# A change to a kernel

A Trainium2 kernel in raw Bass. Each change is traced through the code before it is run; then its result is given, and at the end why.

## The inputs

From the reference program:

~~~python
kernel_name = 'mk_xattn_ffn_d4_seqx_r4_f731e7'
~~~

The reference program's inputs, by name, type and shape:

~~~text
x: float32 [2, 1024, 256]
ctx_1024: float32 [2, 64, 256]
itok_BxS_8_8191: int32 [2, 1024]
itok_BxS2_1_8191: int32 [2, 64]
mask_BxSxS2_if1: int32 [2, 1024, 64]
L0_xattn_w_cq: float32 [256]
L0_xattn_b_cq: float32 []
L0_xattn_w_c: float32 [256]
L0_xattn_b_c: float32 []
L0_xattn_w_q: float32 [256]
L0_xattn_b_q: float32 []
L0_xattn_W_l: float32 [256, 1024]
L0_xattn_b_l: float32 [256]
L0_ffn_wqkv: float32 [2, 256, 1536]
L0_ffn_q_scale: float32 [2, 64]
L0_ffn_k_scale: float32 [2, 64]
L0_ffn_wo: float32 [2, 512, 256]
L0_ffn_ln_g: float32 [2, 256]
L0_ffn_ln_b: float32 [2, 256]
L0_ffn_w1: float32 [2, 256, 1364]
L0_ffn_b1: float32 [2, 1364]
L0_ffn_w2: float32 [2, 682, 256]
L0_ffn_b2: float32 [2, 256]
L1_ffn_w_router: float32 [8, 256]
L1_ffn_w_gate: float32 [512, 256]
L1_ffn_w_down: float32 [8, 256, 512]
L2_xattn_w_q: float32 [256, 256]
L2_xattn_b_q: float32 [256]
L2_xattn_w_k: float32 [256, 256]
L2_xattn_b_k: float32 [256]
L2_xattn_w_v: float32 [256, 256]
L2_xattn_b_v: float32 [256]
L2_xattn_w_o: float32 [256, 256]
L2_xattn_b_o: float32 [256]
L2_ffn_clip_x: float32 [1]
L2_ffn_clip_down: float32 [1]
L2_ffn_w_gate: float32 [704, 256]
L2_ffn_w_up: float32 [704, 256]
L2_ffn_w_down: float32 [256, 704]
L3_xattn_W_q: float32 [256, 256]
L3_xattn_W_k: float32 [256, 256]
L3_xattn_W_v: float32 [256, 256]
L3_xattn_W_o: float32 [256, 256]
L3_ffn_gate_w: float32 [256, 8]
L3_ffn_w1: float32 [8, 256, 512]
L3_ffn_w2: float32 [8, 512, 256]
~~~

## The kernel

This version passes the check below. Parts that the changes do not touch are left out, as marked.

~~~python
from contextlib import ExitStack
import numpy as np
import concourse.bass as bass
from concourse import mybir
ALU = mybir.AluOpType
ACT = mybir.ActivationFunctionType
AX = mybir.AxisListType
F32 = mybir.dt.float32
BF16 = mybir.dt.bfloat16
I32 = mybir.dt.int32
U32 = mybir.dt.uint32
P = 128
BATCH, SEQ, D = 2, 1024, 256
CTX = 64
DCH = D // P
TILES = SEQ // P
ALL_TILES = BATCH * TILES
EPS = 1e-5
MASKED = -1e30
LIFT = 16
class Signal:
    def __init__(self, sem):
        self.sem, self.base, self.per = sem, LIFT, 0
    def each(self, per):
        assert per <= LIFT
        self.per = per
    def at(self, turn, k=1):
        return turn * self.per + (self.base + k)
    def before(self, turn, k=1):
        return turn * self.per + (self.base + k - self.per)
    def close(self, turns=1):
        self.base += self.per * turns
class Chain:
    def __init__(self, sem):
        self.sem = sem
    def begin(self, engine):
        self.engine, self.n = engine, 0
        engine.sem_clear(self.sem)
    def link(self, instruction):
        self.n += 1
        instruction.then_inc(self.sem, 1)
        self.engine.wait_ge(self.sem, self.n)
# ... lines 43 to 48 left out
def flat(ap):
    return ap.rearrange("p a b -> p (a b)")
# ... lines 51 to 63 left out
        self.probs_ready = new("probs_ready")
        self.probsT_psum = new("probsT_psum")
        self.probsT_ready = new("probsT_ready")
        self.mix_psum = new("mix_psum")
        self.mix_ready = new("mix_ready")
        self.mixT_psum = new("mixT_psum")
        self.mixT_ready = new("mixT_ready")
        self.out_psum = new("out_psum")
        self.x_done = new("x_done")
# ... lines 73 to 87 left out
        self.kT_ready = new("kT_ready")
# ... lines 89 to 125 left out
        self.bias_added = new("bias_added")
# ... lines 127 to 135 left out
        self.scaled = new("scaled")
# ... lines 137 to 140 left out
def build(nc, dram, out):
    with ExitStack() as ctx:
        def sem(name):
            return ctx.enter_context(nc.semaphore(name))
        e = Env(nc, dram, out)
        sb = lambda name, shape, dt=F32: ctx.enter_context(nc.sbuf_tensor(name, shape, dt))
        e.psum = ctx.enter_context(nc.psum_tensor("banks", [P, 8, 512], F32))
        e.ps = [e.psum[:, i, :] for i in range(8)]
# ... lines 149 to 151 left out
        e.ident = sb("ident", [P, P])
# ... lines 153 to 155 left out
        e.ctxT = sb("ctxT", [P, DCH, BATCH, CTX])
        e.ctxT2 = sb("ctxT2", [P, DCH, BATCH, 2, CTX])
        e.ctx_tok = sb("ctx_tok", [P, BATCH, D])
# ... lines 159 to 168 left out
        e.chain = {n: Chain(sem(f"{n}_order")) for n in ("dve", "act", "pool", "pe")}
# ... lines 170 to 193 left out
def begin(per, *signals):
    for n in signals:
        n.each(per)
def end(turns, *signals):
    for n in signals:
        n.close(turns)
def stats_dve(e, v, it, b):
    s, dve, row = e.s, e.chain["dve"], tile_of(e.x, it, b)
# ... lines 202 to 224 left out
    both = in_group(e.mean_var, g)
# ... lines 226 to 241 left out
    for ch in range(DCH):
        mm = pe.transpose(e.ps[bank][:, ch * P:(ch + 1) * P], e.cs[:, b, ch * P:(ch + 1) * P], e.ident[:])
    mm.then_inc(s.cT_psum.sem, 1)
def copy_cT(e, act, it, b, bank, used):
# ... lines 246 to 248 left out
    e.nc.scalar.copy(flat(e.cT[:, b, :, :]), e.ps[bank][:, 0:D]).then_inc(s.cT_ready.sem, 1)
def turned_maximum_pe(e, pe, per_partition, one_row, n, bank):
    s = e.s
    pe.wait_ge(s.max_ready.sem, s.max_ready.at(0, 1))
    pe.transpose(e.ps[bank][0:n, 0:P], per_partition, e.ident[:]).then_inc(s.maxima_turned.sem, 1)
    pe.wait_ge(s.maximum_spread.sem, s.maximum_spread.at(0))
    pe.transpose(e.ps[bank][:, P:P + n], one_row, e.ident[0:n, 0:n]).then_inc(s.allreduce.sem, 1)
# ... lines 256 to 263 left out
        self.it, self.b, self.k = it, b, b + 1
        self.n = it * BATCH + b if isinstance(it, int) else None
def pipeline(engine, order, turns, width, item, first, step, cuts=None, wait=None, depth=3):
# ... lines 267 to 285 left out
def turns_of_tiles(engine, order, first, step, depth=3):
    pipeline(engine, order, TILES, 1, lambda it, n: it, first, step, depth=depth)
def tiles(engine, order, first, step, depth=3):
    pipeline(engine, order, TILES, BATCH, Tile, first, step, depth=depth)
# ... lines 290 to 294 left out
        for to, of in ahead.given:
# ... lines 296 to 298 left out
        sb = memory(e, ctx, "l0_ffn_in")
# ... lines 300 to 318 left out
class L0Xattn(Ahead):
    def __init__(self, e, ctx):
        sb = memory(e, ctx, "l0_xattn_in")
        self.w_l = sb("w_l", [P, 8, D])
# ... lines 323 to 325 left out
        super().__init__(e, "l0_xattn", ((e.ident, "ident"), (e.ctxT, "ctxT"), (self.wcol, "L0_w3"), (self.b3, "L0_b3")))
# ... lines 327 to 350 left out
def l0_xattn(e, given, x_loaded, ffn):
    nc, s, d, ps = e.nc, e.s, e.dram, e.ps
    with ExitStack() as ctx:
        sb = memory(e, ctx, "l0_xattn")
        w_l, wcol, b3, b_l = given.w_l, given.wcol, given.b3, given.b_l
# ... lines 356 to 358 left out
        c_all = sb("c_all", [P, ALL_TILES, D])
        cT_all, w_c = ffn.y, ffn.w_c
        nmax = sb("nmax", [P, ALL_TILES])
        a = sb("a", [P, 2, CTX])
# ... lines 363 to 370 stand in the diff
        ngtop = sb("ngtop", [P, BATCH])
        b_att = sb("b_att", [P, ALL_TILES])
        b_att_sum = sb("b_att_sum", [P, BATCH])
        rden = sb("rden", [P, BATCH])
        q2c = sb("q2c", [P, BATCH, DCH])
        weighted = sb("weighted", [P, D])
        dve, act, pool = (e.chain[n] for n in ("dve", "act", "pool"))
# ... lines 378 to 388 stand in the diff
            @block.sync
            def _(sp):
                sp.dma_start(b_l[:], d["L0_b_l"].broadcast_to((P, D))).then_inc(e.loaded, 16)
                load(e, sp, (e.ctx_tok, "ctx_tok"), (w_l, "L0_W_l"), (e.ctxT2, "ctxT2"))
# ... lines 393 to 397 left out
            def _(pe):
                def queries():
                    pe.wait_ge(given.loaded, given.all)
                    for ch in range(DCH):
                        mm = pe.matmul(ps[OUT][0:1, 0:BATCH * CTX], wcol[:, ch, 2:3], e.ctxT[:, ch, :, :],
                                       start=ch == 0, stop=ch == DCH - 1)
                    mm.then_inc(s.prep_psum.sem, 1)
                def transposes(it):
                    pe.wait_ge(s.c_ready.sem, s.c_ready.at(it))
                    pe.wait_ge(s.cT_ready.sem, s.cT_ready.before(it))
                    for b in range(BATCH):
                        for ch in range(DCH):
                            mm = pe.transpose(ps[C_BANK][:, (b * DCH + ch) * P:(b * DCH + ch + 1) * P], e.cs[:, b, ch * P:(ch + 1) * P], e.ident[:])
                    mm.then_inc(s.cT_psum.sem, 1)
                def scores(it):
                    pe.wait_ge(s.cT_ready.sem, s.cT_ready.at(it))
                    pe.wait_ge(s.probs_ready.sem, s.probs_ready.before(it, 2))
                    pe.matmul(ps[SCORES][:, 0:BATCH * CTX], e.ones[:], q_bias[:], start=True, stop=False, skip_group_check=True)
                    for b in range(BATCH):
                        own = slice(b * CTX, (b + 1) * CTX)
                        for ch in range(DCH):
                            mm = pe.matmul(ps[SCORES][:, own], e.cT[:, b, ch, :], qcat[:, ch, b, :], start=False, stop=ch == DCH - 1,
# ... lines 420 to 428 stand in the diff
                    for b in range(BATCH):
# ... lines 430 to 451 stand in the diff
                    transposes(one)
                    pe.wait_ge(s.prep_ready.sem, s.prep_ready.at(0))
                    pe.wait_ge(s.ones_set.sem, s.ones_set.at(0))
                    scores(one)
                    transposes(two)
                    probs_transposed(one)
                    scores(two)
# ... lines 459 to 476 stand in the diff
                    act_.wait_ge(s.cT_psum.sem, s.cT_psum.at(it))
                    act_.wait_ge(s.scores_psum.sem, s.scores_psum.before(it))
                    act_.wait_ge(s.cT_kept.sem, s.cT_kept.before(it))
                    nc.scalar.copy(e.cT[:].rearrange("p b c n -> p (b c n)"), ps[C_BANK]).then_inc(s.cT_ready.sem, 1)
                def exp(it):
                    act_.wait_ge(s.max_ready.sem, s.max_ready.at(it))
                    act_.wait_ge(s.probsT_psum.sem, s.probsT_psum.before(it))
                    for b in range(BATCH):
                        nc.scalar.activation(a[:, b, :], ps[SCORES][:, b * CTX:(b + 1) * CTX], ACT.Exp,
                                             bias=nmax[:, bass.ds(it + b * TILES, 1)],
# ... lines 487 to 499 stand in the diff
                    exp(one)
# ... lines 501 to 515 stand in the diff
                    v.wait_ge(s.cT_psum.sem, s.cT_psum.before(it))
                    v.wait_ge(s.c_kept.sem, s.c_kept.before(it))
                    for b in range(BATCH):
                        k = it + b * TILES
                        c = v.tensor_scalar(e.cs[:, b, :], tile_of(e.x, it, b), flat(e.mean_var[:, bass.ds(k, 1), 0:1]),
                                            e.rstd[:, bass.ds(k, 1)], ALU.subtract, ALU.mult)
                    c.then_inc(s.c_ready.sem, 1)
                def maxima(it):
                    v.wait_ge(s.scores_psum.sem, s.scores_psum.at(it))
# ... lines 525 to 547 stand in the diff
                def queries():
                    v.wait_ge(given.loaded, given.all)
                    for ch in range(DCH):
                        v.tensor_scalar(qcat[:, ch, :, :], e.ctxT[:, ch, :, :], wcol[:, ch, 0:1],
# ... lines 552 to 555 left out
                    v.tensor_scalar(q_bias[0:1, :], ps[OUT][0:1, 0:BATCH * CTX], b_sum[0:1, 0:1], None, ALU.add)\
                     .then_inc(s.prep_ready.sem, 1)
                    v.tensor_copy(e.ident_bf[:], e.ident[:])
                def first(one, two, three):
                    v.memset(e.zero_eps[:, 0:1], 0.0)
                    dve.link(v.memset(e.zero_eps[:, 1:2], EPS))
                    stats(0)
                    queries()
                    v.wait_ge(s.ln_rstd.sem, s.ln_rstd.at(0, 1))
                    normal(one)
                    stats(1)
# ... lines 567 to 572 stand in the diff
                    maxima(two)
# ... lines 574 to 579 stand in the diff
                        normal(four)
# ... lines 581 to 587 stand in the diff
                p.memset(e.ones[:], 1.0).then_inc(s.ones_set.sem, 1)
                pool.link(p.memset(e.neg_half[:], -0.5))
                group_stats_pool(e, p, 0)
                for it in range(TILES):
                    p.wait_ge(s.c_ready.sem, s.c_ready.at(it))
                    p.tensor_copy(pair_of(c_all[:], it), e.cs[:]).then_inc(s.c_kept.sem, 1)
# ... lines 594 to 596 left out
                        p.wait_ge(e.loaded, e.loads)
                    p.wait_ge(s.cT_ready.sem, s.cT_ready.at(it))
                    p.tensor_copy(pair_of(cT_all[:], it), e.cT[:].rearrange("p b c n -> p b (c n)")).then_inc(s.cT_kept.sem, 1)
# ... lines 600 to 605 stand in the diff
            n.each(1)
        s.sums_psum.each(2)
        SPREAD = 32
        PARTS_OF_SUM = P // SPREAD
        with nc.Block(no_gpsimd_drain=True) as block:
            @block.vector
            def _(v):
# ... lines 613 to 618 left out
                v.tensor_copy(weighted[:], ps[1][:, 0:D]).then_inc(s.mix_ready.sem, 1)
                dve.link(v.reciprocal(rden[:], ps[0][:, 0:BATCH]))
# ... lines 621 to 623 left out
                for b in range(BATCH):
                    for ch in range(DCH):
                        v.scalar_tensor_tensor(w_c[:, b, ch, :], w_l[:, 6 + ch, :], q2c[:, b, ch:ch + 1],
                                               w_l[:, ch, :], ALU.mult, ALU.add)
            @block.scalar
            def _(act_):
# ... lines 630 to 633 left out
                ex.then_inc(s.probs_ready.sem, 1)
# ... lines 635 to 644 left out
            def _(pe):
                pe.wait_ge(s.cT_kept.sem, s.cT_kept.base)
                turned_maximum_pe(e, pe, top[:], gtop_row[:], BATCH, 2)
                pe.wait_ge(s.probs_ready.sem, s.probs_ready.at(0))
                pe.matmul(ps[0][:, 0:BATCH], e.ones[:], b_att_sum[:], start=True, stop=True)
                each = ALL_TILES // PARTS_OF_SUM
# ... lines 651 to 656 left out
                pe.wait_ge(s.mix_ready.sem, s.mix_ready.at(0))
                for ch in range(DCH):
                    for b in range(BATCH):
                        own = slice(b * P // BATCH, (b + 1) * P // BATCH)
# ... lines 661 to 665 left out
HEADS, DH = 8, 64
# ... lines 667 to 678 left out
    for at, first, n in ((0, 0, FULL), (FULL, HID, FULL), (2 * FULL, FULL, LAST), (2 * FULL + GATES_AT, HID + FULL, LAST)):
# ... lines 680 to 689 left out
class AttentionEnd:
# ... lines 691 to 705 left out
    def add(self, v, t):
        e, dve, own = self.e, self.e.chain["dve"], self.e.x[:, t::TILES, :]
# ... lines 708 to 715 left out
        v.tensor_tensor(e.mean_var[:, t::TILES, :], e.mean_var[:, t::TILES, :],
                        e.zero_eps[:].unsqueeze(1).broadcast_to((P, BATCH, 2)), ALU.add).then_inc(self.added.sem, 1)
# ... lines 718 to 721 left out
    def end(self):
        end(TILES, self.in_psum, self.added, self.rstd_ready)
def l0_ffn(e, ffn):
    nc, s, d, ps = e.nc, e.s, e.dram, e.psum
    dve, act, pool = (e.chain[n] for n in ("dve", "act", "pool"))
    with ExitStack() as ctx:
        sb = memory(e, ctx, "l0_ffn")
# ... lines 729 to 772 left out
        scaled = s.ln_rstd.base
        begin(4, s.ln_var, s.ln_rstd)
        begin(4 * FPAIRS, s.hid_psum, s.gate_ready, s.ff_ready)
        before = AttentionEnd(e, ffn)
# ... lines 777 to 784 left out
        SCORES, RDEN_T, MIXED, OUT, SHIFTED, H2_T = 2, 2, 3, 4, 4, 5
# ... lines 786 to 813 left out
        with nc.Block(no_gpsimd_drain=True) as block:
# ... lines 815 to 823 left out
            def _(p):
# ... lines 825 to 838 left out
                def widened(m):
                    p.wait_ge(s.rden_ready.sem, s.rden_ready.at(m.turn, m.k))
                    p.wait_ge(s.mixT_psum.sem, s.mixT_psum.at(m.turn, m.k - 1))
                    p.tensor_tensor(rden_wide[:].rearrange("p (h x) -> p h x", x=DH), rden[:, m.b, :].unsqueeze(2).broadcast_to((P, HEADS, DH)),
                                    e.ones[:, 0:1].unsqueeze(2).broadcast_to((P, HEADS, DH)), ALU.mult).then_inc(s.rden_wide.sem, 1)
# ... lines 844 to 870 left out
                def step(old, now, new, after):
                    if now:
                        widened(now)
                    if new:
                        norms(new)
                    if now:
                        shift_rstd(now)
                    if new:
                        q_norms(new)
                    if now:
                        bias_y1(now)
                    if old and old.closes and old.q > 0:
                        rstd_of(old.i, old.q - 1)
                    if old and old.closes and old.q == 3:
                        rstd_of(old.i, 3)
                layers(p, pool, lambda layer: None, opening, step)
            @block.tensor
            def _(pe):
# ... lines 889 to 911 left out
                def scores(m):
                    pe.wait_ge(s.qT_ready.sem, s.qT_ready.at(m.turn, m.k))
                    pe.wait_ge(s.kT_ready.sem, s.kT_ready.at(m.turn, m.k))
                    for g in range(2):
                        if g == 1:
                            pe.wait_ge(s.h2T_ready.sem, s.h2T_ready.at(m.turn, m.k - 1))
                        for half in range(2):
                            for n in range(2):
                                own, j = slice(n * DH, (n + 1) * DH), 2 * g + half
                                mm = pe.matmul(ps[:, SCORES + 2 * g + n, half * 2 * P:(half + 1) * 2 * P], qT[own, m.b, j, :],
                                               flat(kT[own, m.b, j, :, :]), start=True, stop=True, skip_group_check=True)
                                if half == 1:
                                    mm.then_inc(s.scores_psum.sem, 1)
                def probs_transposed(m):
                    for j in range(4):
                        pe.wait_ge(s.probs_ready.sem, s.probs_ready.at(m.turn, 4 * (m.k - 1) + j + 1))
# ... lines 928 to 931 left out
                def mixed(m):
# ... lines 933 to 936 left out
                    mm.then_inc(s.mixT_psum.sem, 1)
# ... lines 938 to 946 left out
                def attention_out(m):
                    pe.wait_ge(s.mix_ready.sem, s.mix_ready.at(m.turn, m.k))
# ... lines 949 to 951 left out
                    mm.then_inc(s.out_psum.sem, 1)
# ... lines 953 to 962 left out
                def ffn_up(m, pair):
# ... lines 964 to 970 left out
                    for j in (2 * pair, 2 * pair + 1):
                        for n in range(1 if j == FCH - 1 else 2):
                            at, to = n * FULL + j * P if j < FCH - 1 else 2 * FULL, (2 * (j % 2) + n) * P
                            for ch in range(DCH):
                                mm = pe.matmul(ps[:, HIDDEN[pair], to:to + P], w1[:, ch, at:at + P],
                                               h2T[:, ch, m.b, :], start=(j % 2, n, ch) == (0, 0, 0), stop=ch == DCH - 1,
                                               skip_group_check=True)
# ... lines 978 to 1054 left out
            def _(a):
# ... lines 1056 to 1066 left out
                def copy_hT(m):
# ... lines 1068 to 1073 left out
                    nc.scalar.copy(hT[:, m.b, 1 - m.odd, 1, 0:1], ps[:, Y_T, D - 1:D]).then_inc(s.hT_ready.sem, 1)
# ... lines 1075 to 1079 left out
                def copy_v(m):
                    a.wait_ge(s.v_psum.sem, s.v_psum.at(m.turn, m.k))
                    a.wait_ge(s.mixed_psum.sem, s.mixed_psum.at(m.turn, m.k - 2))
                    nc.scalar.copy(vv[:, m.b, m.odd, :], ps[:, V, :]).then_inc(s.v_ready.sem, 1)
                def copy_qT(m):
                    a.wait_ge(s.qkT_psum.sem, s.qkT_psum.at(m.turn, m.k))
                    a.wait_ge(s.scores_psum.sem, s.scores_psum.at(m.turn, 4 * (m.k - 2)))
                    nc.scalar.copy(flat(qT[:, m.b, :, :]), ps[:, Q_T, :]).then_inc(s.qT_ready.sem, 1)
                def probs(m):
                    for slot in range(HEADS):
# ... lines 1090 to 1093 left out
                        if slot % 2:
                            ex.then_inc(s.probs_ready.sem, 1)
                def copy_pT(m):
                    for j in range(2, 4):
                        a.wait_ge(s.probsT_psum.sem, s.probsT_psum.at(m.turn, 4 * (m.k - 1) + j + 1))
                        nc.scalar.copy(flat(pT[:, m.b, 4 * j:4 * j + 4, :]), ps[:, SCORES + j, :]).then_inc(s.pT_act.sem, 1)
                def copy_rdenT(m):
                    a.wait_ge(s.mixT_psum.sem, s.mixT_psum.at(m.turn, m.k))
                    a.wait_ge(s.mix_ready.sem, s.mix_ready.at(m.turn, m.k - 1))
                    nc.scalar.copy(flat(rdenT[:]), ps[:, RDEN_T, :]).then_inc(s.mixT_ready.sem, 1)
# ... lines 1104 to 1157 left out
            def _(v):
# ... lines 1159 to 1205 left out
                def copy_kT(m):
                    v.wait_ge(s.qkT_psum.sem, s.qkT_psum.at(m.turn, m.k))
                    v.wait_ge(s.scores_psum.sem, s.scores_psum.at(m.turn, 4 * (m.k - 2)))
                    v.tensor_copy(kT[:, m.b, :, m.odd, :], ps[:, K_T, :].rearrange("p (j n) -> p j n", j=4))\
                     .then_inc(s.kT_ready.sem, 1)
                def maxima(m):
# ... lines 1212 to 1216 left out
                    scaled = dve.mark(score_scale(0))
                    if m.q == 0:
                        scaled = dve.mark(v.tensor_copy(mask_now[:], flat(mask_even[:, bass.ds(m.i, 1), :])))
                    mask = mask32[:, 2, :] if m.odd else mask_now[:]
                    for j in range(4):
# ... lines 1222 to 1224 left out
                        scaled = after
# ... lines 1226 to 1266 left out
                def gated(m, pair):
# ... lines 1268 to 1270 left out
                    for j in (2 * pair, 2 * pair + 1):
                        col, of = 2 * DCH + j, 2 * (j % 2) * P
                        own = units(j)
# ... lines 1274 to 1369 left out
    for to, of in pairs:
# ... lines 1371 to 1375 left out
def l1_xattn(e, *following):
    nc, s, ps = e.nc, e.s, e.ps
    dve = e.chain["dve"]
    with ExitStack() as ctx:
        sb = memory(e, ctx, "l1_xattn")
# ... lines 1381 to 1384 left out
        rec = sb("a_rec", [P, BATCH])
        nmax = sb("nmax", [P, BATCH])
        aT = sb("aT", [P, P])
        two = (s.c_ready, s.cT_psum, s.cT_ready, s.scores_psum, s.max_ready, s.probs_ready, s.mix_psum, s.mix_ready, s.ln_var, s.ln_rstd)
        begin(2, *two)
        begin(1, s.probsT_psum, s.probsT_ready, s.mask_ready)
        with nc.Block(no_gpsimd_drain=True) as block:
# ... lines 1392 to 1396 left out
            def _(pe):
# ... lines 1398 to 1401 left out
                def scores(it):
                    for b in range(BATCH):
                        pe.wait_ge(s.cT_ready.sem, s.cT_ready.at(it, b + 1))
                        pe.wait_ge(s.probs_ready.sem, s.probs_ready.before(it, b + 1))
                        pe.matmul(ps[2 + b][:, 0:BATCH * CTX], e.ident_bf[:], mask[:, bass.ds(it, 1), :].broadcast_to((P, BATCH, CTX)),
                                  start=True, stop=False)
                        for ch in range(DCH):
                            mm = pe.matmul(ps[2 + b][:, 0:BATCH * CTX], e.cT[:, b, ch, :], flat(e.ctxT[:, ch, :, :]), start=False, stop=ch == DCH - 1)
                        mm.then_inc(s.scores_psum.sem, 1)
# ... lines 1411 to 1414 left out
                def mix(it):
                    pe.wait_ge(s.probsT_ready.sem, s.probsT_ready.at(it))
                    for b in range(BATCH):
                        own = slice(b * CTX, (b + 1) * CTX)
# ... lines 1419 to 1421 left out
                def first(new, after):
                    transposes(new)
                    scores(new)
                    transposes(after)
                def step(now, new, after):
                    probs_transposed(now)
                    if new is not None:
                        scores(new)
                    mix(now)
                    if after is not None:
                        transposes(after)
                turns_of_tiles(pe, e.chain["pe"], first, step)
            @block.scalar
            def _(act_):
                def copy(it):
                    for b in range(BATCH):
                        copy_cT(e, act_, it, b, b, s.scores_psum)
# ... lines 1439 to 1449 left out
                def first(new, after):
                    copy(new)
                    exp(new)
                    copy(after)
                def step(now, new, after):
                    copy_aT(now)
                    if new is not None:
                        exp(new)
                    if after is not None:
                        copy(after)
# ... lines 1460 to 1486 left out
                def first(new, after):
                    v.wait_ge(s.ln_rstd.sem, s.ln_rstd.base)
                    normal(new)
                    normal(after)
                    maxima(new)
                def step(now, new, after):
                    reciprocals(now)
                    if new is not None:
                        maxima(new)
                    if after is not None:
                        normal(after)
                    add(now)
# ... lines 1499 to 1511 left out
ITEMS = ALL_TILES * CHOICES
# ... lines 1513 to 1520 left out
    at = np.cumsum([0] + [len(r) for r in rows])
# ... lines 1522 to 1524 left out
        sb = memory(e, ctx, stage + "_in")
# ... lines 1526 to 1534 left out
class Plan:
    def __init__(self, e, ctx, stage, n_tiles, row_width):
        sb = memory(e, ctx, stage)
        self.c_all = sb("c_all", [P, ALL_TILES, D])
# ... lines 1539 to 1544 left out
        self.pairs = e.nc.dram_tensor(f"{stage}_pairs", (P * ITEMS, D), F32).ap()
# ... lines 1546 to 1548 left out
def route(e, ctx, stage, given, plan, n_tiles, w_gate=None, spare=None):
    nc, s, ps = e.nc, e.s, e.ps
    dve = e.chain["dve"]
    sb = memory(e, ctx, stage)
# ... lines 1553 to 1557 left out
    c_all, weights, rows = plan.c_all, plan.weights, plan.rows
# ... lines 1559 to 1604 left out
    with nc.Block(no_gpsimd_drain=True) as block:
# ... lines 1606 to 1627 left out
        def _(pe):
# ... lines 1629 to 1638 left out
            def logits(g):
                pe.wait_ge(s.cT_ready.sem, s.cT_ready.at(0, g + 1))
                for t in (2 * g, 2 * g + 1):
                    for ch in range(DCH):
                        mm = pe.matmul(ps[LOGITS][:, t * E8:t * E8 + P], cT[:, t, ch, :], given.router[:, ch, :], start=ch == 0, stop=ch == DCH - 1,
                                       skip_group_check=True)
# ... lines 1645 to 1683 left out
        def _(v):
# ... lines 1685 to 1772 left out
            for half in range(2):
                own = slice(half * ITEMS // 2, (half + 1) * ITEMS // 2)
# ... lines 1775 to 1792 left out
QCH = -(-QI // P)
# ... lines 1794 to 1798 left out
GU_PIECES = 4
class L2Ffn:
    def __init__(self, e, ctx):
        sb = memory(e, ctx, "l2_ffn_kept")
# ... lines 1803 to 1812 left out
        sb = memory(e, ctx, "l2_ffn_raw")
# ... lines 1814 to 1817 left out
class Quantiser:
    BANK = 6
    def __init__(self, e, ctx, ffn, raw):
        sb = memory(e, ctx, "l2_ffn_weights")
# ... lines 1822 to 1827 left out
    def begin(self):
        s = self.e.s
        begin(1, s.probs_ready, s.ones_set, s.inv_ready, s.scaled, s.clipped, s.prep_ready, s.prep_psum, s.up_w_ready)
    def end(self):
        s = self.e.s
        end(1, s.probs_ready, s.ones_set, s.inv_ready)
        end(PIECES, s.scaled, s.clipped, s.prep_ready, s.prep_psum, s.up_w_ready)
    def of_piece(self, k, gu, d):
        if k < GU_PIECES:
            own = slice(k * 2 * QCH // GU_PIECES, (k + 1) * 2 * QCH // GU_PIECES)
# ... lines 1838 to 1855 left out
        for ch in range(DCH):
# ... lines 1857 to 1870 left out
        of = self.of_piece(k, raw.w_gu, raw.w_d)
        first = k * 2 * QCH // GU_PIECES if k < GU_PIECES else 2 * QCH + k - GU_PIECES
# ... lines 1873 to 1877 left out
        of = self.of_piece(k, self.raw.w_gu, self.raw.w_d)
# ... lines 1879 to 1886 left out
        e, s, ps = self.e, self.e.s, self.e.ps
# ... lines 1888 to 1904 left out
        e, s, ps, ffn = self.e, self.e.s, self.e.ps, self.ffn
        v.wait_ge(s.prep_psum.sem, s.prep_psum.at(k))
        banks = e.psum[:, self.BANK:self.BANK + 2, :].rearrange("p a n -> p (a n)")
# ... lines 1908 to 1916 left out
def shared_hidden_experts(e, ctx, stage, plan, w_down, quantiser, diag):
    nc, s, ps = e.nc, e.s, e.ps
# ... lines 1919 to 1922 left out
    OUT = 3
    SCALED_FROM, CLIPPED_FROM, TURNED_FROM = 1, 4, 11
    DIAGONAL_AT, OF_ONE = (0, 1, 2, 3, 18, 19, 20, 21), ITEMS // 8
# ... lines 1926 to 1928 left out
    with nc.Block(no_gpsimd_drain=True) as block:
# ... lines 1930 to 1968 left out
        def _(v):
            dve.begin(v)
            quantiser.scales(v, dve)
            for t in range(n_tiles):
# ... lines 1973 to 1979 left out
                if t in DIAGONAL_AT:
                    at = DIAGONAL_AT.index(t) * OF_ONE
                    own = slice(at, at + OF_ONE)
# ... lines 1983 to 1999 left out
def own_experts(e, ctx, stage, plan, n_tiles, up_weight, down_weight):
    nc, s, ps = e.nc, e.s, e.ps
    dve = e.chain["dve"]
    sb = memory(e, ctx, stage)
    turns = n_tiles // WIDTH
    c_all, rows, pairs, expert_of, token, to_pair = plan.c_all, plan.rows, plan.pairs, plan.expert_of, plan.token, plan.to_pair
    row = sb("row", [P, WIDTH, D])
# ... lines 2007 to 2009 left out
    per = DCH * MOE_HID // D
# ... lines 2011 to 2013 left out
    three = (s.row_copied, s.rowT_psum, s.rowT_ready, s.up_psum, s.upT_ready, s.down_psum, s.y_copied, s.up_w_ready, s.y_free)
# ... lines 2015 to 2070 left out
            def first(new, after):
                row_transposed(new)
                row_transposed(after)
                up_product(new)
            def step(now, new, after):
                if new:
                    up_product(new)
                if after:
                    row_transposed(after)
                down_product(now)
# ... lines 2081 to 2095 left out
            def first(new, after):
                copy_rowT(new)
                copy_rowT(after)
                silu(new)
            def step(now, new, after):
                if new:
                    silu(new)
                if after:
                    copy_rowT(after)
                copy_y(now)
# ... lines 2106 to 2116 left out
            def first(new, after):
                copy_weights(new)
                copy_weights(after)
                copy_row(new)
                copy_row(after)
            def step(now, new, after):
                if after:
                    copy_row(after)
                    copy_weights(after)
# ... lines 2126 to 2129 left out
    nc, s, ps = e.nc, e.s, e.ps
# ... lines 2131 to 2234 left out
PARTS = 3
XH, XD = 16, 16
class Xattn(Ahead):
    def __init__(self, e, ctx, name, biased, before=None):
        sb = memory(e, ctx, name + "in")
# ... lines 2240 to 2258 left out
def cross_attention(e, name, biased, sink, given, *following):
    nc, s, ps = e.nc, e.s, e.ps
    dve, pool = e.chain["dve"], e.chain["pool"]
    with ExitStack() as ctx:
        sb = memory(e, ctx, name)
# ... lines 2264 to 2276 left out
        rec = sb("rec", [P, BATCH, XH])
# ... lines 2278 to 2297 left out
        two = (s.c_ready, s.cT_psum, s.cT_ready, s.scores_psum, s.max_ready, s.probs_ready, s.rden_ready, s.scaled, s.probsT_psum, s.probsT_ready,
               s.mixT_psum, s.mixT_ready, s.out_psum, s.x_done, s.ln_var, s.ln_rstd,
               s.q_psum, s.q_ready) + ((s.bias_added,) if biased else ())
        begin(1, *once)
        begin(2, s.prep_psum, *two)
        CQ, MO, SCORES, PROBS_T, KEYS, VALUES = 0, 1, 2, 6, 6, 7
# ... lines 2304 to 2397 left out
                def step(behind):
                    behind(queries, 2)
                    behind(projected, 5)
                    behind(probs_transposed, 4)
                    behind(scores, 2)
                    behind(transposed, 1)
                    behind(mix_transposed, 4)
# ... lines 2405 to 2438 left out
                def step(behind):
                    behind(exp, 3)
                    behind(copy_probsT, 4)
                    behind(copy_c, 1)
                    behind(copy_oT, 4)
                    behind(normal, 0)
                    behind(copy_qT, 1)
# ... lines 2446 to 2526 left out
                def step(behind):
                    behind(subtract, 3)
                    behind(stats, 6)
                    behind(add, 5)
                    behind(denominators, 3)
                    behind(maxima, 2)
# ... lines 2533 to 2552 left out
                def step(behind):
                    behind(scale, 3)
                    behind(rstd, 7)
                    if biased:
                        behind(add_bias, 0)
# ... lines 2558 to 2565 left out
    nc, s, ps = e.nc, e.s, e.ps
# ... lines 2567 to 2569 left out
        sb = memory(e, ctx, "l2_ffn")
        w_gu = sb("scratch", [P, 2 * QCH, D])
        amax = sb("amax", [P, ALL_TILES])
        one = sb("one_max", [P, 1])
# ... lines 2574 to 2577 left out
        c_all = sb("c_all", [P, ALL_TILES, D])
# ... lines 2579 to 2626 left out
        def unrolled(engine, order, turns, width, item, first, step, depth):
            order.begin(engine)
            items = [item(n // width, n % width) for n in range(turns * width)] + [None] * depth
            first(*items[0:depth - 1])
            for n in range(turns * width):
                step(*items[n:n + depth])
        def pairs(engine, order, first, step):
            unrolled(engine, order, TILES // 2, 2, Pair, first, step, 3)
        two = (s.scaled, s.clipped, s.c_ready, s.cT_psum, s.cT_ready, s.h_max)
# ... lines 2636 to 2657 left out
                def first(new, after):
                    transposes(new)
                def step(now, new, after):
                    if new:
                        transposes(new)
                    hidden(now)
# ... lines 2664 to 2666 left out
                def copy(m):
                    act_.wait_ge(s.cT_psum.sem, s.cT_psum.at(m.turn, m.k))
                    act_.wait_ge(s.hidden_psum.sem, s.hidden_psum.before(m.turn, QCH * m.k))
                    nc.scalar.copy(xqT[:, m.slot, :, :, :].rearrange("p b c n -> p (b c n)"), ps[m.slot]).then_inc(s.cT_ready.sem, 1)
# ... lines 2671 to 2676 left out
                def first(new, after):
                    copy(new)
                def step(now, new, after):
                    if new:
                        copy(new)
                    gates(now)
# ... lines 2683 to 2699 left out
                def first(new, after):
                    clip(new)
                    clip(after)
                def step(now, new, after):
                    if after:
                        clip(after)
                    product(now)
                    largest(now)
# ... lines 2708 to 2717 left out
                def first(new, after):
                    scale(new)
                    scale(after)
                    rounded(new)
                    rounded(after)
                def step(now, new, after):
                    if after:
                        scale(after)
                        rounded(after)
# ... lines 2727 to 2766 left out
                def first(zero, one, two, three):
                    scale(zero)
                    scale(one)
                    rounded(zero)
                    scale(two)
                    rounded(one)
                    scale(three)
                def step(zero, one, two, three, four):
                    if two:
                        rounded(two)
                    if four:
                        scale(four)
# ... lines 2779 to 2787 left out
                def first(zero, one, two, three):
                    down(zero)
                    down(one)
                def step(zero, one, two, three, four):
                    if two:
                        down(two)
# ... lines 2794 to 2808 left out
                def first(zero, one, two, three):
                    clip(zero)
                    clip(one)
                    scaled_out(zero)
                    clip(two)
                def step(zero, one, two, three, four):
                    if one:
                        scaled_out(one)
                    stats(zero)
                    if three:
                        clip(three)
# ... lines 2820 to 2832 left out
                def first(zero, one, two, three):
                    add(zero)
                def step(zero, one, two, three, four):
                    if one:
                        add(one)
                    rstd(zero)
# ... lines 2839 to 2853 left out
    one = np.float32
# ... lines 2855 to 2860 left out
    both = lambda w: np.stack([w * scale, w / scale], 1)
# ... lines 2862 to 2885 left out
    columns = lambda l: np.concatenate([f["L0_ffn_ln_g"][l], f["L0_ffn_ln_b"][l], padded(f["L0_ffn_b1"][l, :HID]),
                                        padded(f["L0_ffn_b1"][l, HID:])]).reshape(-1, P).T
# ... lines 2888 to 2894 left out
    own, before, none = np.where(k <= q, 0, MASKED), np.where(k >= q, 0, MASKED), np.full((P, P), MASKED)
# ... lines 2896 to 2938 left out
~~~

## The check

Each version is built for the chip and then run in the instruction-level simulator with its race detector on. The run must end, and the outputs must be finite and agree with the reference within bounds. A version can fail by a data race, a semaphore race, a deadlock, NaN or inf, wrong values, a read of memory that it has not written, or a refusal by the build. The simulator fills memory that was never written with NaN and refuses most reads of bytes that still belong to an earlier tile.

## Change 1, to the kernel above

~~~diff
--- before.py
+++ after.py
@@ -363,8 +363,9 @@
         a_sum = sb("a_sum", [P, ALL_TILES])
         a_rec = sb("a_rec", [P, 2])
         aT = sb("aT", [P, P])
-        uv = sb("uv", [P, 2, 2, D])
-        uvT = sb("uvT", [P, 2, 4, P])
+        ctx_w = sb("ctx_w", [P, D])
+        cu = sb("cu", [P, BATCH, D])
+        cuT = sb("cuT", [P, BATCH * DCH, P])
         top = sb("top", [P, BATCH])
         gtop = sb("gtop", [BATCH, 1])
         gtop_row = sb("gtop_row", [BATCH, P])
@@ -378,11 +379,19 @@
         begin(1, s.prep_psum, s.prep_ready, s.ones_set)
         begin(GROUPS, s.ln_var, s.ln_rstd)
         both = (s.c_kept, s.cT_kept, s.c_ready, s.cT_psum, s.cT_ready, s.scores_psum, s.max_ready, s.probsT_psum, s.probsT_ready,
-                s.mix_ready, s.out_psum, s.x_done, s.bias_added)
-        each = (s.probs_ready, s.mix_psum, s.mixT_psum, s.mixT_ready)
+                s.mix_ready, s.out_psum, s.x_done, s.bias_added, s.mixT_psum, s.mixT_ready, s.scaled)
+        each = (s.probs_ready, s.mix_psum)
+        begin(2, s.kT_ready)
         begin(1, *both)
         begin(2, *each)
-        C_BANK, SCORES, MIX, MIX_T, OUT, PROBS_T = 0, 1, 2, 4, 6, 7
+        begin(3, s.mix_psum)
+        C_BANK, SCORES, MIX, MIX_T, OUT, PROBS_T = 0, 1, 2, 4, 5, 7
+        def unrolled(engine, order, first, step):
+            order.begin(engine)
+            each_tile = [*range(TILES), None, None, None]
+            first(*each_tile[0:3])
+            for n in range(TILES):
+                step(*each_tile[n:n + 4])
         e.loads += 16
         pair_of = lambda buf, it: buf.rearrange("p (b t) n -> p b t n", b=BATCH)[:, :, bass.ds(it, 1), :].rearrange("p b t n -> p b (t n)")
         with nc.Block(no_gpsimd_drain=True) as block:
@@ -420,9 +429,13 @@
                                            skip_group_check=True)
                     mm.then_inc(s.scores_psum.sem, 1)
                 def probs_transposed(it):
-                    pe.wait_ge(s.probs_ready.sem, s.probs_ready.at(it, 2))
+                    pe.wait_ge(s.scaled.sem, s.scaled.at(it))
                     pe.wait_ge(s.probsT_ready.sem, s.probsT_ready.before(it))
                     pe.transpose(ps[PROBS_T][:, 0:P], flat(a[:]), e.ident[:]).then_inc(s.probsT_psum.sem, 1)
+                def folded():
+                    for ch in range(DCH):
+                        mm = pe.matmul(ps[MIX_T][:, 0:D], e.ctxT[:, ch, :, :], w_l[:, 2 + ch, :], start=ch == 0, stop=ch == DCH - 1)
+                    mm.then_inc(s.kT_ready.sem, 1)
                 def mix(it):
                     pe.wait_ge(s.probsT_ready.sem, s.probsT_ready.at(it))
                     pe.wait_ge(s.mix_ready.sem, s.mix_ready.before(it))
@@ -430,22 +443,28 @@
                         own = slice(b * CTX, (b + 1) * CTX)
                         pe.matmul(ps[MIX + b][:, 0:D], aT[own, :], e.ctx_tok[own, b, :], start=True, stop=True)\
                           .then_inc(s.mix_psum.sem, 1)
+                def mix_projected(it):
+                    if it >= 2:
+                        pe.wait_ge(s.x_done.sem, s.x_done.at(it - 2))
+                    for b in range(BATCH):
+                        own = slice(b * CTX, (b + 1) * CTX)
+                        mm = pe.matmul(ps[OUT + it % 2][:, b * D:(b + 1) * D], aT[own, :], ctx_w[own, :], start=b == 0, stop=False,
+                                       skip_group_check=True)
+                    mm.then_inc(s.mix_psum.sem, 1)
                 def mix_transposed(it):
                     pe.wait_ge(s.mix_ready.sem, s.mix_ready.at(it))
+                    pe.wait_ge(s.mixT_ready.sem, s.mixT_ready.before(it))
                     for b in range(BATCH):
-                        pe.wait_ge(s.mixT_ready.sem, s.mixT_ready.before(it, b + 1))
-                        for k in range(4):
-                            mm = pe.transpose(ps[MIX_T + b][:, k * P:(k + 1) * P],
-                                              uv[:, b, k // 2, (k % 2) * P:(k % 2 + 1) * P], e.ident[:])
-                        mm.then_inc(s.mixT_psum.sem, 1)
+                        for ch in range(DCH):
+                            k = b * DCH + ch
+                            mm = pe.transpose(ps[MIX_T][:, k * P:(k + 1) * P], cu[:, b, ch * P:(ch + 1) * P], e.ident[:])
+                    mm.then_inc(s.mixT_psum.sem, 1)
                 def project(it):
-                    pe.wait_ge(s.x_done.sem, s.x_done.before(it))
+                    pe.wait_ge(s.mixT_ready.sem, s.mixT_ready.at(it))
                     for b in range(BATCH):
-                        pe.wait_ge(s.mixT_ready.sem, s.mixT_ready.at(it, b + 1))
-                        own = slice(b * D, (b + 1) * D)
-                        for k in range(4):
-                            mm = pe.matmul(ps[OUT][:, own], uvT[:, b, k, :], w_l[:, 2 + k, :], start=(b, k) == (0, 0), stop=k == 3,
-                                           skip_group_check=True)
+                        for ch in range(DCH):
+                            mm = pe.matmul(ps[OUT + it % 2][:, b * D:(b + 1) * D], cuT[:, b * DCH + ch, :], w_l[:, 4 + ch, :], start=False,
+                                           stop=ch == DCH - 1, skip_group_check=True)
                     mm.then_inc(s.out_psum.sem, 1)
                 def first(one, two, three):
                     queries()
@@ -459,18 +478,22 @@
                     transposes(three)
                     pe.wait_ge(e.loaded, e.loads)
                     mix(one)
+                    folded()
+                    pe.wait_ge(s.kT_ready.sem, s.kT_ready.at(0, 2))
+                    mix_projected(one)
                 def step(one, two, three, four):
+                    if three is not None:
+                        scores(three)
                     if two is not None:
                         probs_transposed(two)
-                    if three is not None:
-                        scores(three)
                     mix_transposed(one)
                     if four is not None:
                         transposes(four)
                     if two is not None:
                         mix(two)
+                        mix_projected(two)
                     project(one)
-                turns_of_tiles(pe, e.chain["pe"], first, step, depth=4)
+                unrolled(pe, e.chain["pe"], first, step)
             @block.scalar
             def _(act_):
                 def copy_c(it):
@@ -487,13 +510,15 @@
                                              accum_out=a_sum[:, bass.ds(it + b * TILES, 1)]).then_inc(s.probs_ready.sem, 1)
                 def copy_aT(it):
                     act_.wait_ge(s.probsT_psum.sem, s.probsT_psum.at(it))
-                    act_.wait_ge(s.mix_psum.sem, s.mix_psum.before(it, 2))
+                    act_.wait_ge(s.mix_psum.sem, s.mix_psum.before(it, 3))
                     nc.scalar.copy(aT[:], ps[PROBS_T][:, 0:P]).then_inc(s.probsT_ready.sem, 1)
-                def copy_uvT(it):
+                def copy_ctx_w():
+                    act_.wait_ge(s.kT_ready.sem, s.kT_ready.at(0))
+                    nc.scalar.copy(ctx_w[:], ps[MIX_T][:, 0:D]).then_inc(s.kT_ready.sem, 1)
+                def copy_cuT(it):
                     act_.wait_ge(s.out_psum.sem, s.out_psum.before(it))
-                    for b in range(BATCH):
-                        act_.wait_ge(s.mixT_psum.sem, s.mixT_psum.at(it, b + 1))
-                        nc.scalar.copy(flat(uvT[:, b, :, :]), ps[MIX_T + b][:, :]).then_inc(s.mixT_ready.sem, 1)
+                    act_.wait_ge(s.mixT_psum.sem, s.mixT_psum.at(it))
+                    nc.scalar.copy(flat(cuT[:]), ps[MIX_T]).then_inc(s.mixT_ready.sem, 1)
                 def first(one, two, three):
                     copy_c(one)
                     copy_c(two)
@@ -501,15 +526,16 @@
                     copy_aT(one)
                     copy_c(three)
                     exp(two)
+                    copy_ctx_w()
                 def step(one, two, three, four):
                     if two is not None:
                         copy_aT(two)
-                    copy_uvT(one)
+                    copy_cuT(one)
                     if four is not None:
                         copy_c(four)
                     if three is not None:
                         exp(three)
-                turns_of_tiles(act_, act, first, step, depth=4)
+                unrolled(act_, act, first, step)
             @block.vector
             def _(v):
                 def normal(it):
@@ -525,23 +551,21 @@
                     v.tensor_reduce(nmax[:].rearrange("p (b t) -> p b t", b=BATCH)[:, :, bass.ds(it, 1)],
                                     ps[SCORES][:, 0:BATCH * CTX].rearrange("p (b n) -> p b n", b=BATCH), AX.X, ALU.max, negate=True)\
                      .then_inc(s.max_ready.sem, 1)
+                def divide(it):
+                    v.wait_ge(s.probs_ready.sem, s.probs_ready.at(it, 2))
+                    dve.link(v.reciprocal(a_rec[:].unsqueeze(2), a_sum[:].rearrange("p (b t) -> p b t", b=BATCH)[:, :, it:it + 1]))
+                    v.tensor_tensor(a[:], a[:], a_rec[:].unsqueeze(2).broadcast_to((P, BATCH, CTX)), ALU.mult).then_inc(s.scaled.sem, 1)
                 def mixed(it):
-                    v.wait_ge(s.probs_ready.sem, s.probs_ready.at(it, 2))
-                    for b in range(BATCH):
-                        rec = v.reciprocal(a_rec[:, b:b + 1], a_sum[:, bass.ds(it + b * TILES, 1)])
-                    dve.link(rec)
-                    v.wait_ge(s.mixT_psum.sem, s.mixT_psum.before(it, 2))
-                    for b in range(BATCH):
-                        v.wait_ge(s.mix_psum.sem, s.mix_psum.at(it, b + 1))
-                        u = v.tensor_scalar(uv[:, b, 0, :], ps[MIX + b][:, 0:D], a_rec[:, b:b + 1], None, ALU.mult)
-                    dve.link(u)
+                    v.wait_ge(s.mixT_psum.sem, s.mixT_psum.before(it))
+                    v.wait_ge(s.mix_psum.sem, s.mix_psum.at(it, 2))
                     v.wait_ge(s.c_kept.sem, s.c_kept.at(it))
-                    v.tensor_tensor(uv[:, :, 1, :], uv[:, :, 0, :], pair_of(c_all[:], it), ALU.mult).then_inc(s.mix_ready.sem, 1)
+                    v.tensor_tensor(cu[:], e.psum[:, MIX:MIX + BATCH, 0:D], pair_of(c_all[:], it).rearrange("p b (t n) -> p b t n", t=1)[:, :, 0, :], ALU.mult)\
+                     .then_inc(s.mix_ready.sem, 1)
                 def add(it):
                     v.wait_ge(s.out_psum.sem, s.out_psum.at(it))
                     v.wait_ge(s.bias_added.sem, s.bias_added.at(it))
                     x = pair_of(e.x[:], it)
-                    v.tensor_tensor(x, ps[OUT].rearrange("p (b n) -> p b n", b=BATCH), x, ALU.add).then_inc(s.x_done.sem, 1)
+                    v.tensor_tensor(x, ps[OUT + it % 2].rearrange("p (b n) -> p b n", b=BATCH), x, ALU.add).then_inc(s.x_done.sem, 1)
                 def stats(g):
                     v.wait_ge(x_loaded[g], 16)
                     group_stats_dve(e, v, g)
@@ -567,6 +591,7 @@
                     normal(two)
                     stats(2)
                     maxima(one)
+                    divide(one)
                     v.wait_ge(s.ln_rstd.sem, s.ln_rstd.at(0, 2))
                     normal(three)
                     stats(3)
@@ -574,6 +599,8 @@
                     mixed(one)
                     v.wait_ge(s.ln_rstd.sem, s.ln_rstd.at(0, GROUPS))
                 def step(one, two, three, four):
+                    if two is not None:
+                        divide(two)
                     if three is not None:
                         maxima(three)
                     if four is not None:
@@ -581,7 +608,7 @@
                     if two is not None:
                         mixed(two)
                     add(one)
-                turns_of_tiles(v, dve, first, step, depth=4)
+                unrolled(v, dve, first, step)
             @block.gpsimd
             def _(p):
                 pool.begin(p)
@@ -600,6 +627,7 @@
                     p.tensor_tensor(pair_of(e.x[:], it), pair_of(e.x[:], it), b_l[:].unsqueeze(1).broadcast_to((P, BATCH, D)), ALU.add)\
                      .then_inc(s.bias_added.sem, 1)
         end(TILES, *both, *each)
+        end(1, s.kT_ready)
         end(1, s.prep_psum, s.prep_ready, s.ones_set, s.ln_var, s.ln_rstd)
         s.max_ready.each(2)
         for n in (s.allreduce, s.maxima_turned, s.maximum_spread, s.probs_ready, s.mix_ready):
~~~

### Trace

1. Hunks in order.
- H1: `uv`, `uvT` give way to `ctx_w` [P,D], `cu` [P,2,D], `cuT` [P,4,P].
- H2: `mixT_psum`, `mixT_ready`, `scaled` move to per 1; `kT_ready` per 2; `mix_psum` per 3; `OUT` 6 becomes 5; `unrolled` is added.
- H3: `probs_transposed` waits on `scaled`; new `folded` writes bank 4 and increments `kT_ready`.
- H4: new `mix_projected` writes `ps[OUT + it % 2]`; `mix_transposed` uses bank 4 only; `project` accumulates with `start=False`.
- H5: calls added at the end of PE `first`, and PE `step` reordered; `scores(three)` now precedes `probs_transposed(two)`.
- H6, H7: ACT `copy_aT` count, `copy_ctx_w`, `copy_cuT`.
- H8 to H11: DVE `divide`, new `mixed`, `add` on the alternating bank, calls added.
- H12: `end(1, s.kT_ready)`.

2. Space and banks. SBUF shrinks: 4096 + 4096 bytes out, 1024 + 2048 + 2048 in. Banks: C 0, SCORES 1, MIX 2 and 3, MIX_T 4, OUT 5 and 6, PROBS_T 7. No two names overlap.

3. Semaphore counts, as offsets from base. `mix_psum` gets two increments from `mix` and one from `mix_projected` per tile, three in all, matching `begin(3, ...)`; `end(TILES, ...)` closes 24. `before(it, 3)` = 3·it, met after `mix_projected(it-1)`, the last reader of `aT`. `at(it, 2)` = 3·it+2, met after both `mix` matmuls. `kT_ready`: `folded` gives +1, `copy_ctx_w` waits +1 and gives +2, PE waits +2, `end(1)` closes 2. `scaled`, `mixT_psum` and `mixT_ready` get one each per tile, eight in all.

4. Can the new order deadlock? Trip n has one = n, two = n+1, three = n+2.
- PE `scores(n+2)` needs `probs_ready` 2(n+2), from `exp(n+1)` in ACT step n-1 (or `first`), and `copy_c(n+2)`, also step n-1.
- `probs_transposed(n+1)` needs `divide(n+1)`, the first call of DVE step n, which needs only `exp(n+1)`.
- ACT `exp(n+2)` needs `maxima(n+2)` (after `scores(n+2)`) and `probsT_psum.before(n+2)`, from `probs_transposed(n+1)`.
- `mix_projected(n+1)` needs `x_done.at(n-1)`, from `add(n-1)` in DVE step n-1, which needs `project(n-1)`.
- In `first`, `probs_transposed(0)` needs `divide(0)`, placed after `maxima(one)` and needing `exp(0)`; `copy_ctx_w` comes last on ACT and needs `folded`, whose predecessors need, of ACT's work, only what comes earlier.
At n = 6 `three` is None and at n = 7 `two` is None; each engine skips the matching calls. No cycle appears.

5. `a` is now written in place by DVE. `divide(it)` waits `probs_ready.at(it, 2)`, covering `a` and `a_sum`. PE reads after `scaled.at(it)`. The next `exp` waits `probsT_psum.before`, which follows the transpose and so `divide`. `a_rec` is linked before its read. The next reciprocal waits `probs_ready.at(it+1, 2)`, which follows `scaled.at(it)` through PE and ACT.

6. Bank 4. `folded` writes it; ACT reads after `kT_ready` +1; PE waits +2 before `mix_projected(0)`, hence before `mix_transposed(0)`. Later trips wait `mixT_ready.before(it)`. `cu` is guarded by `mixT_psum.before(it)` and `mix_ready.at(it)`; `cuT` by `out_psum.before(it)` and `mixT_ready.at(it)`. `w_l` is covered by `pe.wait_ge(e.loaded, e.loads)` ahead of `folded`.

7. Bank 5 against `queries`. DVE reads `ps[OUT][0:1, ...]`, increments `prep_ready`, and PE waits `prep_ready.at(0)` long before `mix_projected(0)`. `add(it)` reads bank 5 + it%2; reuse waits `x_done.at(it-2)`.

8. Bank 1 under the reorder. `scores(n+2)` overwrites after `exp(n+1)`, which itself waited `max_ready.at(n+1)`, so both readers are done.

9. Values. Earlier the output was u·W[2:4] + (u·c)·W[4:6], with u the normalised mix. `folded` computes ctxT.T · W[2:4]; the stationary free size is 2·64 = 128, so rows of `ctx_w` are (b, ctx), the same layout as rows of `aT`. `mix_projected` gives u·W[2:4] per batch, `cu` = mix · c, and `project` adds chunks 4 and 5. In bank 5 or 6 only the b = 0 matmul has `start`; b = 1 finds its bits clear and overwrites columns 256:512; `project` then adds. The arithmetic agrees, if the writes land unhindered.

10. Neighbours on PE inside `mix_projected`. For b = 0 the operands are `aT[0:64, :]` and `ctx_w[0:64, :]`; for b = 1 they are `aT[64:128, :]` and `ctx_w[64:128, :]`. The Trainium skill, page "TensorE: Matmul & The Clock Gate", takes the row tile from the operands' start partition and says matmuls in distinct row groups run concurrently. So these are row tiles 0 and 64. Their outputs are `ps[OUT + it % 2][:, 0:256]` and `[:, 256:512]`: one bank, all four quadrants.

11. Does anything separate the two? The loop holds no `wait_ge`, and the only increment is `mm.then_inc(s.mix_psum.sem, 1)` after b = 1. The Trainium skill, page "PSUM — Partial Sum Buffer", states that different row tiles cannot access one bank at once, that software must synchronise them, and that such a pair raised the collision error at four or more columns; these have 256. In-order start and finish of matmuls does not stop them overlapping. The existing `mix` sends its two row tiles to `ps[MIX + b]`, separate banks, and l0_ffn `scores` puts the row tile `n` in the bank index; `mix_projected` departs from that. `skip_group_check=True` is also carried by full-row matmuls in `scores`, and no printed line shows it ordering anything. The conflict occurs on bank 5 at tile 0, at the end of PE `first`, and on every later tile.

12. Operands elsewhere. `mixed` has one PSUM input spanning banks 2 and 3, waited at 3·it+2, and `mix(it+1)` waits `mix_ready.before`. `divide` has SBUF inputs starting at partition 0. `folded` and the transposes stay within one bank. Integer `it` suits `it % 2` and `it >= 2`. The body of `pipeline` is left out. `order.begin` in `unrolled` clears the chain semaphore once; on DVE every link is waited by the same engine.

13. Weighing. Counts, cross-engine waits and arithmetic close. The one open fault is steps 10 and 11: two row tiles writing one PSUM bank back to back with no wait, present on every schedule from tile 0. The forecast is a PSUM bank conflict reported as a data race; a refusal at build time for the same pair is the less likely form.

Verdict before the run: it fails with a data race (chance of passing: 30 in 100).

### Result

The version failed with a data race.

~~~text
PsumBankConflict: PSUM bank conflict (core 0): PE WRITE(banks) and the earlier PE WRITE(banks) both use PSUM bank 5, partitions 0-31, and nothing orders them: the earlier instruction is PE instruction #30 and engine PE is only synchronized with PE instructions through #29. PSUM collision: two Tensor Engine matmuls from different row tiles (stationary operands at SBUF partitions 0 and 64, tiling mode 64x128) write the same PSUM bank quadrant (partitions 0-127 and 0-127) without ordering. The PE array runs different row tiles of one tiling mode concurrently; on trn2 this is NRT error 1004 (PSUM_COLLISION) at 4 or more fp32 columns per matmul and silently wrong sums at 1-2 columns.
Prior Instruction I-239 :  PE Matmult wait:S[kT_ready]>=18 out=[dt.float32@banks_set+2560:[[4096, 128], [1, 256]]] in=[dt.float32@l0_xattn_ctx_w_set:[[256, 64], [1, 256]], dt.float32@l0_xattn_aT_set:[[128, 64], [1, 128]]] start_tensor_calc=True stop_tensor_calc=False tile_size=(64, 128) tile_position=(0, 0) 
Current Instruction I-240 :  PE Matmult out=[dt.float32@banks_set+2816:[[4096, 128], [1, 256]]] in=[dt.float32@l0_xattn_ctx_w_set+16384:[[256, 64], [1, 256]], dt.float32@l0_xattn_aT_set+8192:[[128, 64], [1, 128]]] start_tensor_calc=False stop_tensor_calc=False tile_size=(64, 128) tile_position=(64, 0)  update:S[mix_psum]++1
~~~

## Trying a fix

Step 11 found it: instruction #30, I-239, is the `b = 0` matmul of `mix_projected(0)` at `tile_position=(0, 0)`; I-240 is `b = 1` at `(64, 0)`. Both write bank 5, at `banks_set+2560` and `+2816`. The second needs a wait on the first's completion.

~~~diff
--- before.py
+++ after.py
@@ -451,4 +451,6 @@
                         mm = pe.matmul(ps[OUT + it % 2][:, b * D:(b + 1) * D], aT[own, :], ctx_w[own, :], start=b == 0, stop=False,
                                        skip_group_check=True)
+                        if b == 0:
+                            e.chain["pe"].link(mm)
                     mm.then_inc(s.mix_psum.sem, 1)
                 def mix_transposed(it):
~~~

`link` increments the PE chain semaphore on completion of `b = 0` and waits before `b = 1`; `unrolled` clears it first, and eight links count 1 to 8. `mix_psum` keeps three increments per tile, and no bank or SBUF byte is added. `project` uses all rows, another tiling mode. The remaining risk is a fault hidden behind the first, such as a count in a left-out line of the following block. Chance of passing: 80 in 100.

The patched version passed the check.

The pass confirms that one wait between the two row tiles of `mix_projected` clears the conflict, and that the remaining counts and values hold in the simulator (the patched version was not run on a chip). The patch cures the fault and keeps all of the change; it gives up only the overlap of `b = 0` with `b = 1`. Giving each batch its own bank, as `mix` does, with `start` on both first matmuls, is another mend; as the eight banks are laid out here, it would take the alternation between banks 5 and 6.

## Why change 1 failed

The rule that decides the case is in the message and in the Trainium skill, page "PSUM — Partial Sum Buffer": different row tiles may not access one bank at once, and software must order them. With 256 columns a chip would raise the collision error too (not run). In the lines that the change touches, the only pair of neighbouring row tiles before it was the one in `mix`, protected by `ps[MIX + b]`, one bank per batch.

The trace in hindsight. Steps 10 and 11 decided it. The first result settles the doubt of step 13, since the build accepted the pair and the simulator stopped on it, and of step 11, since `skip_group_check=True` did not suppress the check. That run ended after PE `first` had met its `kT_ready` wait. The pass of the patched version, which differs by one link, bears out the later counts, waits and arithmetic of steps 3 to 9 as far as the check reaches. The trace named no second fault, and none showed.

To carry over. When a change adds back-to-back matmuls whose operands start at different partitions (`own` slices of 64 rows), check the bank and the partitions of each output: for row tiles of one tiling mode, disjoint columns of one bank still collide where the outputs share a 32-partition quadrant, so such row tiles need separate banks, or between them a wait on the first one's completion or an explicit drain.
